# A change to a kernel

A Trainium2 kernel in raw Bass. Each change is traced through the code before it is run; then its result is given, and at the end why.

## The inputs

From the reference program:

~~~python
kernel_name = 'mk_macaron_d1_jaxref_r8_813a41'
~~~

The reference program's inputs, by name, type and shape:

~~~text
L0_attn_x: float32 [16, 512, 128]
L0_attn_Wq: float32 [128, 128]
L0_attn_bq: float32 [128]
L0_attn_Wk: float32 [128, 128]
L0_attn_bk: float32 [128]
L0_attn_Wv: float32 [128, 128]
L0_attn_bv: float32 [128]
L0_attn_Wo: float32 [128, 128]
L0_attn_bo: float32 [128]
L0_attn_head_mask: float32 [16]
L0_ffn_gate_w: float32 [8, 128]
L0_ffn_w_gate: float32 [8, 128, 176]
L0_ffn_w_up: float32 [8, 128, 176]
L0_ffn_w_down: float32 [8, 176, 128]
L0_ffn_sw_gate: float32 [128, 352]
L0_ffn_sw_up: float32 [128, 352]
L0_ffn_sw_down: float32 [352, 128]
~~~

## The kernel

This version passes the check below. Parts that the changes do not touch are left out, as marked.

~~~python
import concourse.bass as bass
from concourse import mybir
from contextlib import ExitStack
F32 = mybir.dt.float32
F32R = mybir.dt.float32r
BF16 = mybir.dt.bfloat16
ALU = mybir.AluOpType
ACT = mybir.ActivationFunctionType
AX = mybir.AxisListType
P = 128
D = 128
E, F, FS = 8, 176, 352
ROUTED, HID = E * F, E * F + FS
TILES = -(-HID // P)
RTILES = ROUTED // P
S = 512
NT = S // P
NB = 16
PARTS = 3
HEADS, HD = 16, 8
QUAD = 4
NQ = HEADS // QUAD
TILES_Q = QUAD * NT
COLS = 32
ROWS = PARTS * PARTS * HD
MAX_ROW = 96
EPS = 1e-5
TOPK_EPS = 1e-20
SCALE = 2.5
assert ROUTED % P == 0
def width(f):
    return min(P, HID - f * P)
class Turn:
    def __init__(self, j, k):
        self.j, self.k, self.par = j, k, k % 2
    def count(self, per, more=0):
        const = self.k * per + more
        return const if isinstance(self.j, int) else self.j * (2 * per) + const
    def half(self, per, more=0):
        const = (self.k // 2) * per + more
        return const if isinstance(self.j, int) else self.j * per + const
    def step(self, n):
        return Turn(self.j, self.k + n)
    def of(self, dram):
        return dram[self.k] if isinstance(self.j, int) else dram[self.j * 2 + self.k]
def need(eng, sem, value):
    if isinstance(value, int) and value <= 0:
        return
    eng.wait_ge(sem, value)
def all_batches(eng, batch):
    batch(Turn(0, 0), True, False)
    batch(Turn(0, 1), False, False)
    with eng.Fori(0, (NB - 4) // 2) as j:
        for k in (2, 3):
            batch(Turn(j, k), False, False)
    batch(Turn(0, NB - 2), False, False)
    batch(Turn(0, NB - 1), False, True)
def split(nc, eng, sem, high, low, full, base):
    nc.vector.tensor_copy(high, full).then_inc(sem, 1)
    eng.wait_ge(sem, base + 1)
    nc.vector.tensor_tensor(low, full, high.bitcast(F32), ALU.subtract).then_inc(sem, 1)
def setup(nc, dram, w):
    with ExitStack() as ctx:
        sb = lambda name, shape: ctx.enter_context(nc.sbuf_tensor(name, shape, F32))
        sem = lambda name: ctx.enter_context(nc.semaphore(name))
        gate, up = sb("gate_full", [P, HID]), sb("up_full", [P, HID])
        down = sb("down_full", [P, TILES, D])
        wq, wk = sb("wq_full", [P, D]), sb("wk_full", [P, D])
        selector = sb("selector_full", [PARTS * E, ROUTED])
        gate_loaded, up_loaded, down_loaded = sem("gate_loaded"), sem("up_loaded"), sem("down_loaded")
        attn_loaded, consts_loaded, done = sem("attn_loaded"), sem("consts_loaded"), sem("setup_done")
        block = ctx.enter_context(nc.Block())
        packs_cleared, pool_init = sem("packs_cleared"), sem("pool_init")
        full_rows = HID // P * P
        @block.sync
        def _(sp):
            for dst, routed, shared, loaded in ((gate, dram["w_gate"], dram["sw_gate"], gate_loaded),
                                                (up, dram["w_up"], dram["sw_up"], up_loaded)):
                sp.dma_start(dst[:, 0:ROUTED].rearrange("d (e f) -> d e f", e=E),
                             routed.rearrange("e d f -> d e f")).then_inc(loaded, 16)
                sp.dma_start(dst[:, ROUTED:HID], shared).then_inc(loaded, 16)
        @block.scalar
        def _(act):
            act.dma_start(down[:, 0:RTILES, :],
                          dram["w_down"].rearrange("e f d -> (e f) d").rearrange("(t p) d -> p t d", p=P)
                          ).then_inc(down_loaded, 16)
            act.dma_start(down[:, RTILES:TILES - 1, :],
                          dram["sw_down"][0:full_rows - ROUTED, :].rearrange("(t p) d -> p t d", p=P)
                          ).then_inc(down_loaded, 16)
            act.dma_start(down[0:width(TILES - 1), TILES - 1, :],
                          dram["sw_down"][full_rows - ROUTED:FS, :]).then_inc(down_loaded, 16)
            act.dma_start(w.gate_w[:], dram["gate_w_t"]).then_inc(consts_loaded, 16)
            act.dma_start(w.ident[:], dram["identity"]).then_inc(consts_loaded, 16)
            act.dma_start(w.rank[:], dram["rank"]).then_inc(consts_loaded, 16)
            act.dma_start(selector[:], dram["selector"]).then_inc(consts_loaded, 16)
            act.dma_start(wq[:], dram["wq_t"]).then_inc(attn_loaded, 16)
            act.dma_start(wk[:], dram["wk_t"]).then_inc(attn_loaded, 16)
            act.dma_start(w.wv[:], dram["wv_t"]).then_inc(attn_loaded, 16)
            act.dma_start(w.wo[:], dram["wo_t"]).then_inc(attn_loaded, 16)
            act.dma_start(w.bq[:], dram["bq"].rearrange("(p a) -> p a", a=1)).then_inc(attn_loaded, 16)
            act.dma_start(w.bk[:], dram["bk"].rearrange("(p a) -> p a", a=1)).then_inc(attn_loaded, 16)
            for dst, name in ((w.bv, "bv"), (w.bo, "bo"), (w.head_mask, "head_mask")):
                act.dma_start(dst[:], dram[name].rearrange("(a n) -> a n", a=1)
                              .to_broadcast([P, dram[name].shape[0]])).then_inc(attn_loaded, 16)
        @block.gpsimd
        def _(pool):
            starts = [(w.values[0][:], 1.0), (w.values[1][:], 1.0), (w.maxima[0][:], 0.0), (w.maxima[1][:], 0.0),
                      (w.zeros[:], 0.0)]
            for buffer in w.pack["k"]:
                starts += [(buffer[64:MAX_ROW, :, :].bitcast(F32), 0.0), (buffer[MAX_ROW:MAX_ROW + PARTS, :, :], 1.0)]
            for n, (buffer, value) in enumerate(starts):
                nc.gpsimd.memset(buffer, value).then_inc(pool_init, 1)
                pool.wait_ge(pool_init, n + 1)
        @block.vector
        def _(dve):
            for buffer in w.pack["q"]:
                nc.vector.memset(buffer[64:MAX_ROW, :, :].bitcast(F32), 0.0).then_inc(packs_cleared, 1)
            nc.vector.memset(w.minus_half[:], -0.5).then_inc(done, 1)
            nc.vector.memset(w.selector[:], 0.0).then_inc(done, 1)
            dve.wait_ge(done, 2)
            dve.wait_ge(consts_loaded, 64)
            nc.vector.tensor_copy(w.ident16[:], w.ident[:]).then_inc(done, 1)
            nc.vector.tensor_copy(w.selector[0:PARTS * E, :], selector[:]).then_inc(done, 1)
            dve.wait_ge(gate_loaded, 32)
            split(nc, dve, done, w.gate[0][:], w.gate[1][:], gate[:], 4)
            dve.wait_ge(up_loaded, 32)
            split(nc, dve, done, w.up[0][:], w.up[1][:], up[:], 6)
            dve.wait_ge(down_loaded, 48)
            last = width(TILES - 1)
            split(nc, dve, done, w.down[0][:, 0:TILES - 1, :], w.down[1][:, 0:TILES - 1, :],
                  down[:, 0:TILES - 1, :], 8)
            split(nc, dve, done, w.down[0][0:last, TILES - 1, :], w.down[1][0:last, TILES - 1, :],
                  down[0:last, TILES - 1, :], 10)
            dve.wait_ge(attn_loaded, 16 * 9)
            split(nc, dve, done, w.wq[0][:], w.wq[1][:], wq[:], 12)
            split(nc, dve, done, w.wk[0][:], w.wk[1][:], wk[:], 14)
            dve.wait_ge(done, 16)
class NormBuffers:
    def __init__(self, sb):
        self.stats = sb("stats", [P, NT, 6])
        self.mean_sum, self.mean_diff, self.m2 = sb("mean_sum", [P, NT]), sb("mean_diff", [P, NT]), sb("m2", [P, NT])
        self.mean, self.diff2, self.var_within = sb("mean", [P, NT]), sb("diff2", [P, NT]), sb("var_within", [P, NT])
        self.var_eps, self.rstd = sb("var_eps", [P, NT]), sb("rstd", [P, NT])
def normalisation(nc, dve, x_in, xn, n, x_in_loaded, stats_done, var_ready, rstd_ready, normed, xn_turned):
    V = nc.vector
    STEPS = 3
    def norm_stats(b):
        dve.wait_ge(x_in_loaded[b.par], b.half(16, 16))
        for t in range(NT):
            last = V.bn_stats(n.stats[:, t, :], x_in[b.par][:, t, :])
        last.then_inc(stats_done, 1)
# ... lines 152 to 166 left out
        need(dve, xn_turned, b.count(1))
        for t in range(NT):
            last = V.tensor_scalar(xn[:, t, :], x_in[b.par][:, t, :], n.mean[:, t:t + 1],
                                   n.rstd[:, t:t + 1], ALU.subtract, ALU.mult)
        last.then_inc(normed, 1)
    return norm_stats, norm_var, norm_apply
def ffn(nc, name, w, src, dst):
    LAG = 3
    RING = 4
    with ExitStack() as ctx:
        sb = lambda n, shape, dt=F32: ctx.enter_context(nc.sbuf_tensor(f"{name}_{n}", shape, dt))
        pb = lambda n, shape=(P, S): ctx.enter_context(nc.psum_tensor(f"{name}_{n}", list(shape), F32))
        sem = lambda n: ctx.enter_context(nc.semaphore(f"{name}_{n}"))
# ... lines 180 to 190 left out
        one = {n: sb(n, [P, NT]) for n in
               ("top", "first_rank", "top2", "second_rank", "total", "total_inv", "sum2", "sum2_eps", "sum2_inv")}
# ... lines 193 to 199 left out
        yt = sb("yt", [P, S])
        p_gate, p_up = pair(pb, "p_gate"), pair(pb, "p_up")
        p_spread = pb("p_spread")
        p_y = pair(pb, "p_y")
        p_prep = pb("p_prep")
        x_in_loaded, x_res_loaded, stored = pair(sem, "x_in_loaded"), pair(sem, "x_res_loaded"), pair(sem, "stored")
        zeroed = sem("zeroed")
        stats_done, var_ready, rstd_ready = sem("stats_done"), sem("var_ready"), sem("rstd_ready")
        normed, xn_turned, xt_copied = sem("normed"), sem("xn_turned"), sem("xt_copied")
        xt_high_ready, xt_low_ready = sem("xt_high_ready"), sem("xt_low_ready")
        logits_ready, z_ready, tanh_ready = sem("logits_ready"), sem("z_ready"), sem("tanh_ready")
        route_step = sem("route_step")
        combine_turned, combine_copied = sem("combine_turned"), sem("combine_copied")
        gate_ready, up_ready, spread_ready = sem("gate_ready"), sem("up_ready"), sem("spread_ready")
        silu_ready, gated_ready, weighted_ready = sem("silu_ready"), sem("gated_ready"), sem("weighted_ready")
        high_ready, low_ready, down_done = sem("high_ready"), sem("low_ready"), sem("down_done")
        y_copied, y_turned, out_ready = sem("y_copied"), sem("y_turned"), sem("out_ready")
        ROUTE_PARTS = (2, 3, 3, 3, 4, 3, 4, 4)
        ROUTE_STEPS = sum(ROUTE_PARTS)
# ... lines 219 to 222 left out
        block = ctx.enter_context(nc.Block())
        @block.sync
        def _(sp):
            def load_in(b):
                need(sp, normed, b.count(1, -1))
                sp.dma_start(x_in[b.par][:], b.of(src_b)).then_inc(x_in_loaded[b.par], 16)
            def batch(b, first, last):
                if not last:
                    load_in(b.step(1))
                need(sp, out_ready, b.count(1, -1))
                sp.dma_start(x_res[b.par][:], b.of(src_b)).then_inc(x_res_loaded[b.par], 16)
                if not first:
                    store(b.step(-1))
            def store(b):
                sp.wait_ge(out_ready, b.count(1, 1))
                sp.dma_start(b.of(dst_b), x_out[b.par][:]).then_inc(stored[b.par], 16)
            load_in(Turn(0, 0))
            all_batches(sp, batch)
            store(Turn(0, NB - 1))
            for par in range(2):
                sp.wait_ge(stored[par], 16 * NB // 2)
        @block.tensor
        def _(pe):
            def three(out, weights, high, low, start, stop):
                nc.tensor.matmul(out, weights[0], high, start=start, stop=False)
                nc.tensor.matmul(out, weights[1], high, start=False, stop=False)
                return nc.tensor.matmul(out, weights[0], low, start=False, stop=stop)
            def prep_transpose(b):
                pe.wait_ge(normed, b.count(1, 1))
                need(pe, combine_copied, b.count(1))
                for t in range(NT):
                    last = nc.tensor.transpose(p_prep[:, t * P:(t + 1) * P], xn[:, t, :], w.ident[:])
                last.then_inc(xn_turned, 1)
            def prep_logits(b):
                pe.wait_ge(xt_copied, b.count(1, 1))
                for t in range(NT):
                    last = nc.tensor.matmul(p_prep[:, t * E:(t + 1) * E], xt[:, t * P:(t + 1) * P],
                                            w.gate_w[:], start=True, stop=True)
                last.then_inc(logits_ready, 1)
# ... lines 262 to 276 left out
            def spread(b, f):
                need(pe, weighted_ready, b.count(RTILES, f))
                if f == 0:
                    pe.wait_ge(combine_copied, b.count(1, 1))
                nc.tensor.matmul(p_spread[:], w.selector[:, f * P:(f + 1) * P], combine_t[b.par][:],
                                 start=True, stop=True).then_inc(spread_ready, 1)
# ... lines 283 to 289 left out
            def final_transpose(b):
                pe.wait_ge(y_copied, b.count(1, 1))
                for t in range(NT):
                    last = nc.tensor.transpose(p_y[b.par][:, t * P:(t + 1) * P], yt[:, t * P:(t + 1) * P], w.ident[:])
                last.then_inc(y_turned, 1)
            def batch(b, first, last):
                pe.wait_ge(xt_low_ready, b.count(1, 1))
                for f in range(TILES):
                    gate_up(b, f)
                    if f >= LAG:
                        down(b, f - LAG)
                    elif not first:
                        down(b.step(-1), TILES + f - LAG)
                    if f < RTILES:
                        spread(b, f)
                    if f == 4 and not first:
                        final_transpose(b.step(-1))
                    if not last:
                        if f == 3:
                            prep_transpose(b.step(1))
                        if f == 4:
                            prep_logits(b.step(1))
                        if f == TILES - 1:
                            prep_combine(b.step(1))
# ... lines 314 to 323 left out
        def _(act):
            def xt_copy(b):
                act.wait_ge(xn_turned, b.count(1, 1))
                need(act, logits_ready, b.count(1))
                need(act, xt_low_ready, b.count(1))
                nc.scalar.activation(xt[:], p_prep[:], ACT.Copy).then_inc(xt_copied, 1)
            def xt_split(b):
                act.wait_ge(xt_copied, b.count(1, 1))
                need(act, up_ready, b.count(TILES, -TILES))
                nc.scalar.activation(xt_high[b.par][:], xt[:], ACT.Copy).then_inc(xt_high_ready, 1)
            def tanh(b):
                act.wait_ge(z_ready, b.count(1, 1))
                nc.scalar.activation(small["tanh"][:], small["z"][:], ACT.Tanh, scale=0.5).then_inc(tanh_ready, 1)
            def combine_copy(b):
                act.wait_ge(combine_turned, b.count(1, 1))
                need(act, spread_ready, b.count(RTILES, -RTILES))
                nc.scalar.activation(combine_t[b.par][0:PARTS * E, :], p_prep[:].bitcast(BF16)[0:PARTS * E, 0:S],
                                     ACT.Copy).then_inc(combine_copied, 1)
            def silu_tile(b, f):
                n = width(f)
                act.wait_ge(gate_ready, b.count(TILES, f + 1))
                need(act, gated_ready, b.count(TILES, f - 1))
                nc.scalar.activation(silu[f % 2][0:n, :], p_gate[f % 2][0:n, :], ACT.Silu).then_inc(silu_ready, 1)
            def high_tile(b, f):
                n, s = width(f), slot(b, f)
                if f < RTILES:
                    act.wait_ge(weighted_ready, b.count(RTILES, f + 1))
                else:
                    act.wait_ge(gated_ready, b.count(TILES, f + 1))
                need(act, down_done, b.count(TILES, f + 1 - RING))
                nc.scalar.activation(hid_high[s][0:n, :], hidden[s][0:n, :], ACT.Copy).then_inc(high_ready, 1)
            def y_copy(b):
                act.wait_ge(down_done, b.count(TILES, TILES))
                need(act, y_turned, b.count(1))
                nc.scalar.activation(yt[:], p_y[b.par][:], ACT.Copy).then_inc(y_copied, 1)
            def batch(b, first, last):
                for f in range(TILES):
                    silu_tile(b, f)
                    if f == 0 and not first:
                        combine_copy(b)
                    if f > 0:
                        high_tile(b, f - 1)
                    elif not first:
                        high_tile(b.step(-1), TILES - 1)
                    if f == 3 and not first:
                        y_copy(b.step(-1))
                    if not last:
                        if f == 3:
                            xt_copy(b.step(1))
                        if f == 4:
                            xt_split(b.step(1))
                        if f == 6:
                            tanh(b.step(1))
            xt_copy(Turn(0, 0))
            xt_split(Turn(0, 0))
            tanh(Turn(0, 0))
            combine_copy(Turn(0, 0))
            all_batches(act, batch)
            high_tile(Turn(0, NB - 1), TILES - 1)
            y_copy(Turn(0, NB - 1))
        @block.gpsimd
        def _(pool):
            def rstd_batch(b):
                pool.wait_ge(var_ready, b.count(1, 1))
                need(pool, normed, b.count(1))
                nc.gpsimd.tensor_tensor(norm.rstd[:], norm.var_eps[:], w.minus_half[:], ALU.pow).then_inc(rstd_ready, 1)
            def xt_rest(b):
                pool.wait_ge(xt_high_ready, b.count(1, 1))
                nc.gpsimd.tensor_tensor(xt_low[b.par][:], xt[:], xt_high[b.par][:].bitcast(F32),
                                        ALU.subtract).then_inc(xt_low_ready, 1)
            def low_tile(b, f):
                n, s = width(f), slot(b, f)
                pool.wait_ge(high_ready, b.count(TILES, f + 1))
                nc.gpsimd.tensor_tensor(hid_low[s][0:n, :], hidden[s][0:n, :],
                                        hid_high[s][0:n, :].bitcast(F32), ALU.subtract).then_inc(low_ready, 1)
            def batch(b, first, last):
                for f in range(TILES):
                    if f > 0:
                        low_tile(b, f - 1)
                    elif not first:
                        low_tile(b.step(-1), TILES - 1)
                    if not last:
                        if f == 1:
                            rstd_batch(b.step(1))
                        if f == 5:
                            xt_rest(b.step(1))
            for par in range(2):
                nc.gpsimd.memset(combine_t[par][:], 0.0).then_inc(zeroed, 1)
            rstd_batch(Turn(0, 0))
            xt_rest(Turn(0, 0))
            all_batches(pool, batch)
            low_tile(Turn(0, NB - 1), TILES - 1)
        @block.vector
        def _(dve):
            V = nc.vector
# ... lines 419 to 422 left out
            def route(b, part):
                z, rank = small["z"], w.rank
                done = [sum(ROUTE_PARTS[:part])]
                def step(instruction):
                    instruction.then_inc(route_step, 1)
                    done[0] += 1
                    dve.wait_ge(route_step, b.count(ROUTE_STEPS, done[0]))
                if part == 0:
                    dve.wait_ge(logits_ready, b.count(1, 1))
                    need(dve, tanh_ready, b.count(1))
                    step(V.tensor_reduce(one["top"][:], logits, AX.X, ALU.max))
                    V.tensor_tensor(z[:], logits, per_token(one["top"]), ALU.subtract).then_inc(z_ready, 1)
                    dve.wait_ge(z_ready, b.count(1, 1))
                    step(V.scalar_tensor_tensor(small["first_ranks"][:], z[:], 0.0, rank[:], ALU.is_equal, ALU.mult))
                if part == 1:
                    step(V.tensor_reduce(one["first_rank"][:], small["first_ranks"][:], AX.X, ALU.max))
                    step(V.tensor_tensor(small["first"][:], rank[:], per_token(one["first_rank"]), ALU.is_equal))
# ... lines 440 to 446 left out
                    step(V.tensor_tensor(small["second"][:], rank[:], per_token(one["second_rank"]), ALU.is_equal))
# ... lines 448 to 483 left out
            def weighted_tile(b, f):
                dve.wait_ge(gated_ready, b.count(TILES, f + 1))
                dve.wait_ge(spread_ready, b.count(RTILES, f + 1))
                need(dve, low_ready, b.count(TILES, f + 1 - RING))
                V.tensor_tensor(hidden[slot(b, f)][:], gated[f % 2][:], p_spread[:], ALU.mult).then_inc(weighted_ready, 1)
            def residual(b):
                dve.wait_ge(y_turned, b.count(1, 1))
                dve.wait_ge(x_res_loaded[b.par], b.half(16, 16))
                need(dve, stored[b.par], b.half(16))
                V.scalar_tensor_tensor(x_out[b.par][:], p_y[b.par][:].rearrange("p (t d) -> p t d", d=D), 0.5,
                                       x_res[b.par][:], ALU.mult, ALU.add).then_inc(out_ready, 1)
            def batch(b, first, last):
                for f in range(TILES):
                    if 0 < f <= RTILES:
                        weighted_tile(b, f - 1)
                    gated_tile(b, f)
                    if f == 5 and not first:
                        residual(b.step(-1))
                    if not last:
                        if f == 0:
                            norm_stats(b.step(1))
                        if f == 1:
                            norm_var(b.step(1))
                        if f == 2:
                            norm_apply(b.step(1))
                        if 5 <= f < 5 + len(ROUTE_PARTS):
                            route(b.step(1), f - 5)
# ... lines 511 to 518 left out
def attention(nc, w, src, dst):
    TILES_B = NQ * TILES_Q
    RING = 2 * QUAD
    PACK_DMA, MAX_DMA = 2 * PARTS * PARTS * 16, PARTS * 16
    inv_sqrt = 1.0 / HD ** 0.5
    with ExitStack() as ctx:
        sb = lambda n, shape, dt=F32: ctx.enter_context(nc.sbuf_tensor(f"attn_{n}", shape, dt))
        pb = lambda n: ctx.enter_context(nc.psum_tensor(f"attn_{n}", [P, S], F32))
        sem = lambda n: ctx.enter_context(nc.semaphore(f"attn_{n}"))
# ... lines 528 to 535 left out
        full = {o: sb(f"{o}_full", [P, S]) for o in "qk"}
        rest = {o: sb(f"{o}_rest", [P, S]) for o in "qk"}
        parts = {o: sb(f"{o}_parts", [P, PARTS, S], BF16) for o in "qk"}
        pack, values, maxima, zeros = w.pack, w.values, w.maxima, w.zeros
# ... lines 540 to 554 left out
        copied = {o: sem(f"{o}_copied") for o in "qk"}
        first, second, third = ({o: sem(f"{o}_{n}") for o in "qk"} for n in ("first", "second", "third"))
        rested = {o: sem(f"{o}_rested") for o in "qk"}
        v_ready = sem("v_ready")
        packed = pair(sem, "packed")
# ... lines 560 to 566 left out
        NORM_STEPS, MAX_STEPS = 3, 4
        src_b = src.rearrange("(b p t) d -> b p t d", p=P, t=NT)
        dst_b = dst.rearrange("(b p t) d -> b p t d", p=P, t=NT)
        def there(b, n=0):
            return not isinstance(b.j, int) or b.k + n < NB
        def quad(b, g):
            return b.step(g // NQ), g % NQ
        block = ctx.enter_context(nc.Block())
        @block.sync
        def _(sp):
            def load_in(b):
                need(sp, normed, b.count(1, -1))
                sp.dma_start(x_in[b.par][:], b.of(src_b)).then_inc(x_in_loaded[b.par], 16)
            def load_res(b):
                need(sp, bias_ready, b.count(1, -1))
                sp.dma_start(x_res[b.par][:], b.of(src_b)).then_inc(x_res_loaded[b.par], 16)
            def store(b):
                sp.wait_ge(out_ready, b.count(1, 1))
                sp.dma_start(b.of(dst_b), x_out[b.par][:]).then_inc(stored[b.par], 16)
            def pack_operands(b):
                for n, ready in enumerate((first, second, third)):
                    sp.wait_ge(ready["q"], b.count(1, 1))
                    for j in range(PARTS):
                        r = (n * PARTS + j) * HD
                        sp.dma_start(pack["q"][b.par][r:r + HD, :, :], parts["q"][:, n, :])\
                            .then_inc(packed[b.par], 16)
                    sp.wait_ge(ready["k"], b.count(1, 1))
                    for i in range(PARTS):
                        r = (i * PARTS + n) * HD
                        sp.dma_start(pack["k"][b.par][r:r + HD, :, :], parts["k"][:, n, :])\
                            .then_inc(packed[b.par], 16)
            def pack_max(b, g):
                sp.wait_ge(max_step, b.count(MAX_STEPS * NQ, MAX_STEPS * (g + 1)))
                for i in range(PARTS):
                    sp.dma_start(pack["q"][b.par][MAX_ROW + i:MAX_ROW + i + 1, g * QUAD:(g + 1) * QUAD, :],
                                 max_parts[g % 2][:, i, :]).then_inc(max_packed[g % 2], 16)
            def batch(b, is_first, is_last):
                load_res(b)
                if there(b, 2):
                    load_in(b.step(2))
                pack_max(b, 1)
                if there(b, 1):
                    pack_operands(b.step(1))
                pack_max(b, 2)
                if not is_first:
                    store(b.step(-1))
                pack_max(b, 3)
                if there(b, 1):
                    pack_max(b.step(1), 0)
            begin = Turn(0, 0)
            load_in(begin)
            load_in(begin.step(1))
            pack_operands(begin)
            pack_max(begin, 0)
            all_batches(sp, batch)
            store(Turn(0, NB - 1))
            for par in range(2):
                sp.wait_ge(stored[par], 16 * NB // 2)
        @block.tensor
        def _(pe):
            def quad_out(b, g):
                need(pe, norm_step, b.count(NORM_STEPS * NQ, NORM_STEPS * (g + 1)))
            def turn_x(b):
                pe.wait_ge(normed, b.count(1, 1))
                quad_out(b.step(-2), 2)
                for t in range(NT):
                    last = nc.tensor.transpose(p_x[:, t * P:(t + 1) * P], xn[:, t, :], w.ident[:])
                last.then_inc(xn_turned, 1)
# ... lines 635 to 652 left out
            def score_max(b, g, t, h):
                n = g * TILES_Q + t * QUAD + h
                need(pe, max_read, b.count(TILES_B, n + 1 - len(p_max)))
                nc.tensor.matmul(p_max[n % len(p_max)][:], pack["q"][b.par][0:MAX_ROW, g * QUAD + h, t * P:(t + 1) * P],
                                 pack["k"][b.par][0:MAX_ROW, g * QUAD + h, :], start=True, stop=True)\
                    .then_inc(max_tile, 1)
# ... lines 659 to 665 left out
            def times_values(b, g, t):
                m = g * NT + t
                pe.wait_ge(exp_ready, b.count(TILES_B, (m + 1) * QUAD))
                if t == 0:
                    need(pe, o_copied, b.count(NQ, g))
# ... lines 671 to 729 left out
            def maxima_of(b, g, t):
                if g == 0 and t == 0:
                    pe.wait_ge(packed[b.par], b.half(PACK_DMA, PACK_DMA))
                for h in range(QUAD):
                    score_max(b, g, t, h)
            def batch(b, is_first, is_last):
                for g in range(NQ):
                    ahead = quad(b, g + 2)
                    for t in range(NT):
                        if t == 0:
                            pe.wait_ge(max_packed[g % 2], b.count(MAX_DMA * NQ // 2, MAX_DMA * (g // 2 + 1)))
                            if g == 2 and there(ahead[0]):
                                pe.wait_ge(packed[ahead[0].par], ahead[0].half(PACK_DMA, PACK_DMA))
                        tiles = {"M": iter(range(QUAD)), "E": iter(range(QUAD))}
                        for half, ops in enumerate(("EMEM", "MEME")):
                            for op in ops:
                                h = next(tiles[op])
                                if op == "E":
                                    score_exp(b, g, t, h)
                                elif there(ahead[0]):
                                    score_max(*ahead, t, h)
                            if half == 0:
                                pieces(b, (g, t), is_first)
                            elif t > 0:
                                times_values(b, g, t - 1)
                            elif g > 0:
                                times_values(b, g - 1, NT - 1)
                            elif not is_first:
                                times_values(b.step(-1), NQ - 1, NT - 1)
# ... lines 759 to 804 left out
        def _(act):
            def x_copy(b):
                act.wait_ge(xn_turned, b.count(1, 1))
                need(act, projected["v"], b.count(1))
                need(act, xt_low_ready, b.count(1))
                nc.scalar.activation(xt[:], p_x[:], ACT.Copy).then_inc(xt_copied, 1)
            def x_high(b):
                act.wait_ge(xt_copied, b.count(1, 1))
                need(act, projected["k"], b.count(1))
                nc.scalar.activation(xt_high[:], xt[:], ACT.Copy).then_inc(xt_high_ready, 1)
            def operand(b, o, bias):
                act.wait_ge(projected[o], b.count(1, 1))
                need(act, third[o], b.count(1))
                nc.scalar.activation(full[o][:], p_x[:], ACT.Identity, bias=bias[:]).then_inc(copied[o], 1)
            def operand_first(b, o):
                act.wait_ge(copied[o], b.count(1, 1))
                need(act, packed[1 - b.par], b.step(-1).half(PACK_DMA, PACK_DMA)
                     if there_before(b) else 0)
                nc.scalar.activation(parts[o][:, 0, :], full[o][:], ACT.Copy).then_inc(first[o], 1)
            def there_before(b):
                return not isinstance(b.j, int) or b.k > 0
            def operand_second(b, o):
                act.wait_ge(rested[o], b.count(1, 1))
                nc.scalar.activation(parts[o][:, 1, :], rest[o][:], ACT.Copy).then_inc(second[o], 1)
            def negate_max(b, g):
                act.wait_ge(max_turned, b.count(NQ, g + 1))
                need(act, max_step, b.count(MAX_STEPS * NQ, MAX_STEPS * g))
                nc.scalar.activation(max_neg[:], p_x[0:TILES_Q, 0:P], ACT.Copy, scale=-1.0).then_inc(max_negated, 1)
            def exponential(b, g, t, h):
                n = g * TILES_Q + t * QUAD + h
                act.wait_ge(exp_tile, b.count(TILES_B, n + 1))
                need(act, pv_done, b.count(TILES_B // QUAD, n // QUAD - 1))
                nc.scalar.activation(exps[n % RING][:], p_exp[n % len(p_exp)][:], ACT.Exp, scale=inv_sqrt)\
                    .then_inc(exp_ready, 1)
            def copy_o(b, g):
                act.wait_ge(pv_done, b.count(TILES_B // QUAD, (g + 1) * NT))
                need(act, o_turned, b.count(NQ, g - 1))
                nc.scalar.activation(o_raw[g % 2][:], p_o[:], ACT.Copy).then_inc(o_copied, 1)
            def copy_ot(b):
                act.wait_ge(norm_turned, b.count(1, 1))
                need(act, out_projected, b.count(1))
                nc.scalar.activation(ot[:], p_x[:], ACT.Copy).then_inc(ot_copied, 1)
            def batch(b, is_first, is_last):
                for g in range(NQ):
                    for t in range(NT):
                        for h in range(QUAD):
                            exponential(b, g, t, h)
                            if h % 2:
                                pieces(b, (g, t, h // 2), is_first)
# ... lines 854 to 886 left out
            x_high(begin)
            for o, bias in (("q", w.bq), ("k", w.bk)):
                operand(begin, o, bias)
                operand_first(begin, o)
            for o in "qk":
                operand_second(begin, o)
            negate_max(begin, 0)
            x_copy(begin.step(1))
            x_high(begin.step(1))
            all_batches(act, batch)
            copy_o(end, NQ - 1)
            copy_ot(end)
        @block.gpsimd
        def _(pool):
            G = nc.gpsimd
            def rstd_batch(b):
                pool.wait_ge(var_ready, b.count(1, 1))
                need(pool, normed, b.count(1))
                G.tensor_tensor(norm.rstd[:], norm.var_eps[:], w.minus_half[:], ALU.pow).then_inc(rstd_ready, 1)
            def x_rest(b):
                pool.wait_ge(xt_high_ready, b.count(1, 1))
                G.tensor_tensor(xt_low[:], xt[:], xt_high[:].bitcast(F32), ALU.subtract).then_inc(xt_low_ready, 1)
            def operand_rest(b, o):
                pool.wait_ge(first[o], b.count(1, 1))
                G.tensor_tensor(rest[o][:], full[o][:], parts[o][:, 0, :], ALU.subtract).then_inc(rested[o], 1)
            def operand_third(b, o):
                pool.wait_ge(second[o], b.count(1, 1))
                G.tensor_tensor(parts[o][:, 2, :], rest[o][:], parts[o][:, 1, :], ALU.subtract).then_inc(third[o], 1)
            def split_max(b, g):
                out = max_parts[g % 2]
                at = lambda n: b.count(MAX_STEPS * NQ, MAX_STEPS * g + n)
                pool.wait_ge(max_negated, b.count(NQ, g + 1))
                need(pool, max_packed[g % 2], b.count(MAX_DMA * NQ // 2, MAX_DMA * (g // 2)))
                G.tensor_tensor(out[:, 0, :], max_neg[:], zeros[:], ALU.add).then_inc(max_step, 1)
                pool.wait_ge(max_step, at(1))
                G.tensor_tensor(max_rest[:], max_neg[:], out[:, 0, :], ALU.subtract).then_inc(max_step, 1)
                pool.wait_ge(max_step, at(2))
                G.tensor_tensor(out[:, 1, :], max_rest[:], zeros[:], ALU.add).then_inc(max_step, 1)
                pool.wait_ge(max_step, at(3))
                G.tensor_tensor(out[:, 2, :], max_rest[:], out[:, 1, :], ALU.subtract).then_inc(max_step, 1)
            def add_bias(b):
                pool.wait_ge(x_res_loaded[b.par], b.half(16, 16))
                need(pool, out_ready, b.count(1))
                G.tensor_tensor(x_bias[:], x_res[b.par][:], w.bo[:].unsqueeze(1).to_broadcast([P, NT, D]),
                                ALU.add).then_inc(bias_ready, 1)
            def batch(b, is_first, is_last):
                c = b.step(1)
                split_max(b, 1)
                if there(b, 2):
                    rstd_batch(b.step(2))
                if there(b, 1):
                    for part in (operand_rest, operand_third):
                        part(c, "q")
                        part(c, "k")
                split_max(b, 2)
                add_bias(b)
                split_max(b, 3)
                if there(b, 1):
                    split_max(c, 0)
                if there(b, 2):
                    x_rest(b.step(2))
            begin = Turn(0, 0)
            rstd_batch(begin)
            x_rest(begin)
            rstd_batch(begin.step(1))
            for part in (operand_rest, operand_third):
                part(begin, "q")
                part(begin, "k")
            split_max(begin, 0)
            x_rest(begin.step(1))
            all_batches(pool, batch)
        @block.vector
        def _(dve):
            V = nc.vector
# ... lines 961 to 995 left out
            def batch(b, is_first, is_last):
                for g in range(NQ):
                    ahead = quad(b, g + 2)
                    for t in range(NT):
                        for h in range(QUAD):
                            if there(ahead[0]):
                                take_max(*ahead, t, h)
                            if h % 2:
                                pieces(b, (g, t, h // 2), is_first)
# ... lines 1005 to 1035 left out
class Weights:
    def __init__(self, nc, ctx):
        sb = lambda name, shape, dt=F32: ctx.enter_context(nc.sbuf_tensor(name, shape, dt))
        both = lambda name, shape: [sb(f"{name}_high", shape, F32R), sb(f"{name}_low", shape, F32R)]
        self.gate, self.up = both("gate", [P, HID]), both("up", [P, HID])
        self.down = both("down", [P, TILES, D])
        self.wq, self.wk = both("wq", [P, D]), both("wk", [P, D])
        self.wv, self.wo = sb("wv", [P, D]), sb("wo", [P, D])
        self.bq, self.bk, self.bv, self.bo = sb("bq", [P, 1]), sb("bk", [P, 1]), sb("bv", [P, D]), sb("bo", [P, D])
        self.head_mask, self.gate_w = sb("head_mask", [P, HEADS]), sb("gate_w", [P, E])
        self.rank = sb("rank", [P, NT, E])
        self.ident, self.ident16 = sb("ident", [P, P]), sb("ident16", [P, P], BF16)
        self.selector = sb("selector", [P, ROUTED], BF16)
        self.minus_half = sb("minus_half", [P, NT])
        self.pack = {o: [sb(f"{o}_pack{i}", [P, HEADS, S], BF16) for i in range(2)] for o in "qk"}
        self.values = [sb(f"values{i}", [P, NT, HEADS, COLS]) for i in range(2)]
        self.maxima = [sb(f"maxima{i}", [P, P]) for i in range(2)]
        self.zeros = sb("zeros", [TILES_Q, P])
def program(nc, dram, out):
    after_ffn = nc.dram_tensor("after_ffn", [NB * S, D], F32, kind="Internal").ap()
    after_attn = nc.dram_tensor("after_attn", [NB * S, D], F32, kind="Internal").ap()
    with ExitStack() as ctx:
        w = Weights(nc, ctx)
        setup(nc, dram, w)
        x = dram["x"].rearrange("b s d -> (b s) d")
        y = out.rearrange("b s d -> (b s) d")
        ffn(nc, "ffn1", w, x, after_ffn)
        attention(nc, w, after_ffn, after_attn)
        ffn(nc, "ffn2", w, after_attn, y)
def kernel(**inputs):
    import numpy as np
    import concourse.bacc as bacc
    from concourse.bass_utils import run_bass_kernel_spmd
    data = {k.replace("L0_attn_", "").replace("L0_ffn_", ""): np.asarray(v) for k, v in inputs.items()}
    arrays = {k: data[k] for k in ("x", "bq", "bk", "bv", "bo", "head_mask", "w_gate", "w_up", "w_down",
                                   "sw_gate", "sw_up", "sw_down")}
    by_d = lambda a: a.reshape(-1, HEADS, HD).swapaxes(1, 2).reshape(a.shape)
    arrays |= {"bq": by_d(data["bq"]), "bk": by_d(data["bk"])}
    arrays |= {"wq_t": by_d(data["Wq"].T), "wk_t": by_d(data["Wk"].T), "wv_t": data["Wv"].T, "wo_t": data["Wo"].T,
               "gate_w_t": data["gate_w"].T}
    arrays["identity"] = np.eye(P, dtype=np.float32)
    arrays["rank"] = np.ascontiguousarray(np.broadcast_to(np.arange(E, 0, -1, dtype=np.float32), (P, NT, E)))
    expert = np.arange(ROUTED) // F
    arrays["selector"] = (np.arange(PARTS * E)[:, None] % E == expert[None, :]).astype(np.float32)
    arrays = {f"in_{k}": np.ascontiguousarray(a) for k, a in arrays.items()}
    nc = bacc.Bacc("TRN2", target_bir_lowering=False, num_devices=1)
    dram = {k[3:]: nc.dram_tensor(k, a.shape, mybir.dt.from_np(a.dtype), kind="ExternalInput").ap()
            for k, a in arrays.items()}
    out = nc.dram_tensor("out", (NB, S, D), F32, kind="ExternalOutput").ap()
    program(nc, dram, out)
    result = run_bass_kernel_spmd(nc, [arrays], core_ids=[0])
    return result.results[0]["out"]
~~~

## The check

Each version is built for the chip and then run in the instruction-level simulator with its race detector on. The run must end, and the outputs must be finite and agree with the reference within bounds. A version can fail by a data race, a semaphore race, a deadlock, NaN or inf, wrong values, a read of memory that it has not written, or a refusal by the build. The simulator fills memory that was never written with NaN and refuses most reads of bytes that still belong to an earlier tile. The race detector takes semaphore waits and drains, with what follows from them, as order. Queue order serves between TensorE's matmuls and transposes, except in the row-tile case below; on another engine it does not order a compute instruction's write after an earlier compute instruction's read, whatever the distance. It also counts as data races, when nothing orders them, two engines on one PSUM bank and 32-partition quadrant, reads included; two matmuls from different row tiles of one tiling mode into one bank and quadrant; and two Pool instructions in which different Q7 cores both read or both write the same 16 partitions, the cores being counted from each operand's start partition. A wait on an engine's compute instruction covers its earlier compute instructions. Most reads of SBUF or PSUM bytes last written under another tensor's name are refused, padding included.

## Change 1, to the kernel above

~~~diff
--- before.py
+++ after.py
@@ -55,10 +55,6 @@
             batch(Turn(j, k), False, False)
     batch(Turn(0, NB - 2), False, False)
     batch(Turn(0, NB - 1), False, True)
-def split(nc, eng, sem, high, low, full, base):
-    nc.vector.tensor_copy(high, full).then_inc(sem, 1)
-    eng.wait_ge(sem, base + 1)
-    nc.vector.tensor_tensor(low, full, high.bitcast(F32), ALU.subtract).then_inc(sem, 1)
 def setup(nc, dram, w):
     with ExitStack() as ctx:
         sb = lambda name, shape: ctx.enter_context(nc.sbuf_tensor(name, shape, F32))
@@ -68,10 +64,18 @@
         wq, wk = sb("wq_full", [P, D]), sb("wk_full", [P, D])
         selector = sb("selector_full", [PARTS * E, ROUTED])
         gate_loaded, up_loaded, down_loaded = sem("gate_loaded"), sem("up_loaded"), sem("down_loaded")
-        attn_loaded, consts_loaded, done = sem("attn_loaded"), sem("consts_loaded"), sem("setup_done")
+        qk_loaded, attn_loaded, consts_loaded = sem("qk_loaded"), sem("attn_loaded"), sem("consts_loaded")
+        selector_cleared, high_done, low_done = sem("selector_cleared"), sem("high_done"), sem("low_done")
         block = ctx.enter_context(nc.Block())
-        packs_cleared, pool_init = sem("packs_cleared"), sem("pool_init")
         full_rows = HID // P * P
+        last = width(TILES - 1)
+        splits = [(gate_loaded, 32, gate[:], w.gate[0][:], w.gate[1][:]),
+                  (up_loaded, 32, up[:], w.up[0][:], w.up[1][:]),
+                  (down_loaded, 48, down[:, 0:TILES - 1, :], w.down[0][:, 0:TILES - 1, :], w.down[1][:, 0:TILES - 1, :]),
+                  (down_loaded, 48, down[0:last, TILES - 1, :], w.down[0][0:last, TILES - 1, :],
+                   w.down[1][0:last, TILES - 1, :]),
+                  (qk_loaded, 32, wq[:], w.wq[0][:], w.wq[1][:]),
+                  (qk_loaded, 32, wk[:], w.wk[0][:], w.wk[1][:])]
         @block.sync
         def _(sp):
             for dst, routed, shared, loaded in ((gate, dram["w_gate"], dram["sw_gate"], gate_loaded),
@@ -79,6 +83,18 @@
                 sp.dma_start(dst[:, 0:ROUTED].rearrange("d (e f) -> d e f", e=E),
                              routed.rearrange("e d f -> d e f")).then_inc(loaded, 16)
                 sp.dma_start(dst[:, ROUTED:HID], shared).then_inc(loaded, 16)
+            sp.dma_start(wq[:], dram["wq_t"]).then_inc(qk_loaded, 16)
+            sp.dma_start(wk[:], dram["wk_t"]).then_inc(qk_loaded, 16)
+            sp.dma_start(w.gate_w[:], dram["gate_w_t"]).then_inc(attn_loaded, 16)
+            sp.dma_start(w.rank[:], dram["rank"]).then_inc(attn_loaded, 16)
+            sp.dma_start(w.wv[:], dram["wv_t"]).then_inc(attn_loaded, 16)
+            sp.dma_start(w.wo[:], dram["wo_t"]).then_inc(attn_loaded, 16)
+            sp.dma_start(w.bq[:], dram["bq"].rearrange("(p a) -> p a", a=1)).then_inc(attn_loaded, 16)
+            sp.dma_start(w.bk[:], dram["bk"].rearrange("(p a) -> p a", a=1)).then_inc(attn_loaded, 16)
+            for dst, name in ((w.bv, "bv"), (w.bo, "bo"), (w.head_mask, "head_mask")):
+                sp.dma_start(dst[:], dram[name].rearrange("(a n) -> a n", a=1)
+                             .to_broadcast([P, dram[name].shape[0]])).then_inc(attn_loaded, 16)
+            sp.wait_ge(attn_loaded, 16 * 9)
         @block.scalar
         def _(act):
             act.dma_start(down[:, 0:RTILES, :],
@@ -87,54 +103,26 @@
             act.dma_start(down[:, RTILES:TILES - 1, :],
                           dram["sw_down"][0:full_rows - ROUTED, :].rearrange("(t p) d -> p t d", p=P)
                           ).then_inc(down_loaded, 16)
-            act.dma_start(down[0:width(TILES - 1), TILES - 1, :],
-                          dram["sw_down"][full_rows - ROUTED:FS, :]).then_inc(down_loaded, 16)
-            act.dma_start(w.gate_w[:], dram["gate_w_t"]).then_inc(consts_loaded, 16)
+            act.dma_start(down[0:last, TILES - 1, :], dram["sw_down"][full_rows - ROUTED:FS, :]
+                          ).then_inc(down_loaded, 16)
             act.dma_start(w.ident[:], dram["identity"]).then_inc(consts_loaded, 16)
-            act.dma_start(w.rank[:], dram["rank"]).then_inc(consts_loaded, 16)
             act.dma_start(selector[:], dram["selector"]).then_inc(consts_loaded, 16)
-            act.dma_start(wq[:], dram["wq_t"]).then_inc(attn_loaded, 16)
-            act.dma_start(wk[:], dram["wk_t"]).then_inc(attn_loaded, 16)
-            act.dma_start(w.wv[:], dram["wv_t"]).then_inc(attn_loaded, 16)
-            act.dma_start(w.wo[:], dram["wo_t"]).then_inc(attn_loaded, 16)
-            act.dma_start(w.bq[:], dram["bq"].rearrange("(p a) -> p a", a=1)).then_inc(attn_loaded, 16)
-            act.dma_start(w.bk[:], dram["bk"].rearrange("(p a) -> p a", a=1)).then_inc(attn_loaded, 16)
-            for dst, name in ((w.bv, "bv"), (w.bo, "bo"), (w.head_mask, "head_mask")):
-                act.dma_start(dst[:], dram[name].rearrange("(a n) -> a n", a=1)
-                              .to_broadcast([P, dram[name].shape[0]])).then_inc(attn_loaded, 16)
-        @block.gpsimd
-        def _(pool):
-            starts = [(w.values[0][:], 1.0), (w.values[1][:], 1.0), (w.maxima[0][:], 0.0), (w.maxima[1][:], 0.0),
-                      (w.zeros[:], 0.0)]
-            for buffer in w.pack["k"]:
-                starts += [(buffer[64:MAX_ROW, :, :].bitcast(F32), 0.0), (buffer[MAX_ROW:MAX_ROW + PARTS, :, :], 1.0)]
-            for n, (buffer, value) in enumerate(starts):
-                nc.gpsimd.memset(buffer, value).then_inc(pool_init, 1)
-                pool.wait_ge(pool_init, n + 1)
+            for loaded, value, full, high, _ in splits:
+                act.wait_ge(loaded, value)
+                nc.scalar.activation(high, full, ACT.Copy).then_inc(high_done, 1)
         @block.vector
         def _(dve):
-            for buffer in w.pack["q"]:
-                nc.vector.memset(buffer[64:MAX_ROW, :, :].bitcast(F32), 0.0).then_inc(packs_cleared, 1)
-            nc.vector.memset(w.minus_half[:], -0.5).then_inc(done, 1)
-            nc.vector.memset(w.selector[:], 0.0).then_inc(done, 1)
-            dve.wait_ge(done, 2)
-            dve.wait_ge(consts_loaded, 64)
-            nc.vector.tensor_copy(w.ident16[:], w.ident[:]).then_inc(done, 1)
-            nc.vector.tensor_copy(w.selector[0:PARTS * E, :], selector[:]).then_inc(done, 1)
-            dve.wait_ge(gate_loaded, 32)
-            split(nc, dve, done, w.gate[0][:], w.gate[1][:], gate[:], 4)
-            dve.wait_ge(up_loaded, 32)
-            split(nc, dve, done, w.up[0][:], w.up[1][:], up[:], 6)
-            dve.wait_ge(down_loaded, 48)
-            last = width(TILES - 1)
-            split(nc, dve, done, w.down[0][:, 0:TILES - 1, :], w.down[1][:, 0:TILES - 1, :],
-                  down[:, 0:TILES - 1, :], 8)
-            split(nc, dve, done, w.down[0][0:last, TILES - 1, :], w.down[1][0:last, TILES - 1, :],
-                  down[0:last, TILES - 1, :], 10)
-            dve.wait_ge(attn_loaded, 16 * 9)
-            split(nc, dve, done, w.wq[0][:], w.wq[1][:], wq[:], 12)
-            split(nc, dve, done, w.wk[0][:], w.wk[1][:], wk[:], 14)
-            dve.wait_ge(done, 16)
+            nc.vector.memset(w.minus_half[:], -0.5)
+            nc.vector.memset(w.selector[:], 0.0).then_inc(selector_cleared, 1)
+            for n, (_, _, full, high, low) in enumerate(splits):
+                dve.wait_ge(high_done, n + 1)
+                nc.vector.tensor_tensor(low, full, high.bitcast(F32), ALU.subtract).then_inc(low_done, 1)
+                if n == 0:
+                    dve.wait_ge(consts_loaded, 32)
+                    nc.vector.tensor_copy(w.ident16[:], w.ident[:])
+                    dve.wait_ge(selector_cleared, 1)
+                    nc.vector.tensor_copy(w.selector[0:PARTS * E, :], selector[:])
+            dve.wait_ge(low_done, len(splits))
 class NormBuffers:
     def __init__(self, sb):
         self.stats = sb("stats", [P, NT, 6])
@@ -170,7 +158,7 @@
                                    n.rstd[:, t:t + 1], ALU.subtract, ALU.mult)
         last.then_inc(normed, 1)
     return norm_stats, norm_var, norm_apply
-def ffn(nc, name, w, src, dst):
+def ffn(nc, name, w, src, dst, clears=()):
     LAG = 3
     RING = 4
     with ExitStack() as ctx:
@@ -203,7 +191,7 @@
         p_y = pair(pb, "p_y")
         p_prep = pb("p_prep")
         x_in_loaded, x_res_loaded, stored = pair(sem, "x_in_loaded"), pair(sem, "x_res_loaded"), pair(sem, "stored")
-        zeroed = sem("zeroed")
+        zeroed, cleared = sem("zeroed"), sem("cleared")
         stats_done, var_ready, rstd_ready = sem("stats_done"), sem("var_ready"), sem("rstd_ready")
         normed, xn_turned, xt_copied = sem("normed"), sem("xn_turned"), sem("xt_copied")
         xt_high_ready, xt_low_ready = sem("xt_high_ready"), sem("xt_low_ready")
@@ -402,11 +390,18 @@
                         low_tile(b, f - 1)
                     elif not first:
                         low_tile(b.step(-1), TILES - 1)
+                    if isinstance(b.j, int) and to_clear:
+                        need(pool, low_ready, b.count(TILES, f))
+                        buffer, value = to_clear.pop(0)
+                        nc.gpsimd.memset(buffer, value).then_inc(cleared, 1)
+                        pool.wait_ge(cleared, len(clears) - len(to_clear))
                     if not last:
                         if f == 1:
                             rstd_batch(b.step(1))
                         if f == 5:
                             xt_rest(b.step(1))
+            to_clear = list(clears)
+            assert len(clears) <= 4 * TILES
             for par in range(2):
                 nc.gpsimd.memset(combine_t[par][:], 0.0).then_inc(zeroed, 1)
             rstd_batch(Turn(0, 0))
@@ -571,6 +566,11 @@
             return not isinstance(b.j, int) or b.k + n < NB
         def quad(b, g):
             return b.step(g // NQ), g % NQ
+        def pack_operand(eng, b, o, n):
+            eng.wait_ge((first, second, third)[n][o], b.count(1, 1))
+            for m in range(PARTS):
+                r = (n * PARTS + m if o == "q" else m * PARTS + n) * HD
+                eng.dma_start(pack[o][b.par][r:r + HD, :, :], parts[o][:, n, :]).then_inc(packed[b.par], 16)
         block = ctx.enter_context(nc.Block())
         @block.sync
         def _(sp):
@@ -583,18 +583,6 @@
             def store(b):
                 sp.wait_ge(out_ready, b.count(1, 1))
                 sp.dma_start(b.of(dst_b), x_out[b.par][:]).then_inc(stored[b.par], 16)
-            def pack_operands(b):
-                for n, ready in enumerate((first, second, third)):
-                    sp.wait_ge(ready["q"], b.count(1, 1))
-                    for j in range(PARTS):
-                        r = (n * PARTS + j) * HD
-                        sp.dma_start(pack["q"][b.par][r:r + HD, :, :], parts["q"][:, n, :])\
-                            .then_inc(packed[b.par], 16)
-                    sp.wait_ge(ready["k"], b.count(1, 1))
-                    for i in range(PARTS):
-                        r = (i * PARTS + n) * HD
-                        sp.dma_start(pack["k"][b.par][r:r + HD, :, :], parts["k"][:, n, :])\
-                            .then_inc(packed[b.par], 16)
             def pack_max(b, g):
                 sp.wait_ge(max_step, b.count(MAX_STEPS * NQ, MAX_STEPS * (g + 1)))
                 for i in range(PARTS):
@@ -606,7 +594,9 @@
                     load_in(b.step(2))
                 pack_max(b, 1)
                 if there(b, 1):
-                    pack_operands(b.step(1))
+                    for n in range(PARTS):
+                        pack_operand(sp, b.step(1), "q", n)
+                        pack_operand(sp, b.step(1), "k", n)
                 pack_max(b, 2)
                 if not is_first:
                     store(b.step(-1))
@@ -616,7 +606,8 @@
             begin = Turn(0, 0)
             load_in(begin)
             load_in(begin.step(1))
-            pack_operands(begin)
+            for n in range(PARTS):
+                pack_operand(sp, begin, "q", n)
             pack_max(begin, 0)
             all_batches(sp, batch)
             store(Turn(0, NB - 1))
@@ -890,6 +881,8 @@
                 operand_first(begin, o)
             for o in "qk":
                 operand_second(begin, o)
+            for n in range(PARTS):
+                pack_operand(act, begin, "k", n)
             negate_max(begin, 0)
             x_copy(begin.step(1))
             x_high(begin.step(1))
@@ -1051,6 +1044,15 @@
         self.values = [sb(f"values{i}", [P, NT, HEADS, COLS]) for i in range(2)]
         self.maxima = [sb(f"maxima{i}", [P, P]) for i in range(2)]
         self.zeros = sb("zeros", [TILES_Q, P])
+    def attention_starts(self):
+        starts = [(v[:, t, :, :], 1.0) for v in self.values for t in range(NT)]
+        starts += [(m[:], 0.0) for m in self.maxima] + [(self.zeros[:], 0.0)]
+        for o in "qk":
+            for pack in self.pack[o]:
+                starts += [(pack[64:MAX_ROW, h:h + QUAD, :].bitcast(F32), 0.0) for h in range(0, HEADS, QUAD)]
+        for pack in self.pack["k"]:
+            starts += [(pack[MAX_ROW:MAX_ROW + PARTS, h:h + 2, :], 1.0) for h in range(0, HEADS, 2)]
+        return starts
 def program(nc, dram, out):
     after_ffn = nc.dram_tensor("after_ffn", [NB * S, D], F32, kind="Internal").ap()
     after_attn = nc.dram_tensor("after_attn", [NB * S, D], F32, kind="Internal").ap()
@@ -1059,7 +1061,7 @@
         setup(nc, dram, w)
         x = dram["x"].rearrange("b s d -> (b s) d")
         y = out.rearrange("b s d -> (b s) d")
-        ffn(nc, "ffn1", w, x, after_ffn)
+        ffn(nc, "ffn1", w, x, after_ffn, w.attention_starts())
         attention(nc, w, after_ffn, after_attn)
         ffn(nc, "ffn2", w, after_attn, y)
 def kernel(**inputs):
~~~

### Trace

1. The hunks in order.
- `split` is removed.
- `setup` gains `qk_loaded`, `selector_cleared`, `high_done`, `low_done` and a `splits` list of six; `done`, `packs_cleared`, `pool_init` go.
- SP takes the `wq`, `wk` loads (`qk_loaded`) and nine loads on `attn_loaded`, then waits for 144.
- ScalarE keeps `down`, `ident`, `selector` loads and writes the F32R high parts; the Pool block goes; VectorE writes the low parts.
- `ffn` gains `clears` and semaphore `cleared`; Pool issues one memset per tile outside the loop.
- `pack_operand` replaces `pack_operands`; batch 0 q packs issue from SP, k packs from ScalarE, all on `packed[0]`.
- `attention_starts` lists the memsets; `ffn1` receives them.

2. Setup counts. `gate_w`, `rank`, `wv`, `wo`, `bq`, `bk`, `bv`, `bo`, `head_mask` are nine DMAs: 144, matching `sp.wait_ge(attn_loaded, 16 * 9)`. `qk_loaded` totals 32, `consts_loaded` 32 (`ident`, `selector`), `down_loaded` 48, gate and up 32 each. Every wait asks for the full total, so no partial count meets it.

3. Splits. ScalarE waits on `loaded`, then copies `full` to `high`, incrementing `high_done`. VectorE's `wait_ge(high_done, n + 1)` orders its read of `high`, and through ScalarE's wait its read of `full`. Is F32R legal as an activation output? The Trainium skill does not say; the kernel's own `xt_split` writes `xt_high` by the same Copy, and `xt_rest` reads it with `.bitcast(F32)`, but its dtype line is left out, so this stays a small build risk. `last = width(13)`: HID = 1408 + 352 = 1760, TILES = 14, last = 96; the two `down` slices are disjoint.

4. VectorE neighbours. `w.selector` memset then partial copy: ordered by `dve.wait_ge(selector_cleared, 1)`. The `ident16` copy follows `consts_loaded` 32. `minus_half` memset and both copies carry no increment; `dve.wait_ge(low_done, 6)` is on a later VectorE instruction, and the check counts such a wait as covering earlier ones. Readers sit in later blocks. With the Pool block gone, only `pool_init` self-waits vanish.

5. Clears, count. Values 2×4 = 8, maxima 2, zeros 1, zero rows 4 packs × 4 = 16, one rows 2 × 8 = 16: 43 ≤ 56. At trace time the batches with integer `j` are k = 0, 1, 14, 15: 14 + 14 + 14 + 1 = 43. All are issued, the last at batch 15, f = 0. After each pop `len(clears) - len(to_clear)` equals the memsets issued: 1 first, 29 at batch 14 f = 0, 43 last. The loop body adds none, so the constants hold. For `ffn2` `to_clear` is empty.

6. The new wait `need(pool, low_ready, b.count(TILES, f))`. Batch 0, f = 0: value 0, skipped. Batch 0, f = 1: `low_tile(b, 0)` has just been issued, value 1. Batch 1, f = 0: `low_tile(b.step(-1), 13)` is the 14th, value 14. Batch 14, f = 5: 196 + 5 = 201 issued. Pool alone increments `low_ready`, always before the wait: no deadlock.

7. Pool against Pool, before each memset. The check refuses two unordered Pool instructions where different cores both read or both write the same 16 partitions, cores counted from each operand's start. The Trainium skill, GPSIMD Engine Reference, warns that consecutive Pool instructions are no barrier between cores. For every f > 0, and f = 0 past batch 0, the `low_ready` wait covers all earlier Pool work, including `rstd_batch` and `xt_rest` issued before that `low_tile`. Batch 0, f = 0 has no such wait: the memset of `values[0][:, 0, :, :]` runs beside `xt_rest`. Both start at partition 0, so core k writes partitions 16k to 16k+15 in each, on different bytes. No conflict.

8. Pool against Pool, after each memset. `pool.wait_ge(cleared, ...)` holds the next instruction. The shifted memsets, starts 64 and 96, are entries 12 to 43, all with both waits: entry 12 is batch 0, f = 11, wait `low_ready` ≥ 11. Entry 43 is followed by its wait before `low_tile(b, 0)`.

9. Shapes and coverage. `pack[64:96, h:h+4, :]` is 4×512 bf16 per partition; as F32 it is 4×256, offset h·1024 bytes, aligned. Rows 64 to 95 of all 16 heads are covered for q and k, both parities; rows 96 to 98 of k in pairs of heads, 8 pieces. ROWS = 72, so DMAs fill rows 0 to 71, memsets 72 to 95, `pack_max` q rows 96 to 98. The coverage equals the removed memsets, under the same `Weights` names. The printed `ffn` lines do not touch these tensors, and the memsets complete before Pool leaves the block through the last `cleared` wait. Attention starts in a later `nc.Block()`, the boundary that also carries `after_ffn`.

10. `pack_operand` rows. q: (3n + m)·8; k: (3m + n)·8; the removed code used the same expressions. The steady-state order q, k per n is unchanged, with the same waits.

11. Batch 0 on `packed[0]`. Nine SP DMAs and nine ScalarE DMAs give 288 = PACK_DMA. PE waits `b.half(PACK_DMA, PACK_DMA)` = 288. `operand_first` of batch 1 waits `packed[0]` ≥ 288. Can later increments fill it? Batch 2's packs need `first` ≥ 3, which follows `operand_first` of batches 1 and 2 on ScalarE, after that wait. The Trainium skill, DMA: Bandwidth & Descriptors, warns of partial counts; only the full 288 is waited for. Whether the build accepts one semaphore from two HWDGE queues, the Trainium skill does not say.

12. Deadlock at ScalarE's k packs? It waits `first["k"]` ≥ 1 and `second["k"]` ≥ 1, its own activations, then `third["k"]` ≥ 1. Pool's preamble: `rstd_batch(begin)`, `x_rest(begin)`, `rstd_batch(begin.step(1))`, rest q, k, third q, k. `operand_second` already needed `rested`, past the second `rstd_batch`; `operand_third` needs only `second`. So `third["k"]` arrives. `negate_max(begin, 0)` needs `max_turned`, which follows `score_max`, which needs `packed[0]` = 288; the k DMAs are issued before it. SP's `pack_max(begin, 0)` follows its q packs. No cycle.

13. Reads of `parts["k"]` by ScalarE's DMAs follow the semaphore of each writer. The next write, batch 1 `operand_first`, waits for 288; `operand_second` and `operand_third` follow from it through `rested` and `second`. PE and VectorE preamble lines and `pieces` are left out.

14. No fault follows from the printed lines. The riskiest new access is the Pool memset at partition 64 or 96 among `low_tile` instructions, closed by `need(pool, low_ready, b.count(TILES, f))` before and `pool.wait_ge(cleared, ...)` after. Residual risks are the shared `packed[0]` across two queues and the F32R activation output. The forecast is a pass.

Verdict before the run: it passes the check (chance of passing: 80 in 100).

### Result

The version passed the check.

## Why change 1 passed

A near version failed with a data race:

~~~text
RaceCondition: Serialization hazard (Pool instruction with Q7 core 4 writing SBUF partitions 64-79 then Pool instruction with Q7 core 0 writing SBUF partitions 64-79): the earlier instruction is Pool instruction #33 and engine Pool is only synchronized with Pool instructions through #32 when the current instruction issues; two Q7 cores both reading, or both writing, the same 16 SBUF partitions at the same time can corrupt data and hang the Pool engine (seen on trn2 hardware). Make the Pool engine wait for the earlier instruction's completion before it issues the current one.
Earlier instruction:
[cut]
~~~

From that version to this one:

~~~diff
--- before.py
+++ after.py
@@ -391,4 +391,9 @@
                     elif not first:
                         low_tile(b.step(-1), TILES - 1)
+                    if isinstance(b.j, int) and to_clear:
+                        need(pool, low_ready, b.count(TILES, f))
+                        buffer, value = to_clear.pop(0)
+                        nc.gpsimd.memset(buffer, value).then_inc(cleared, 1)
+                        pool.wait_ge(cleared, len(clears) - len(to_clear))
                     if not last:
                         if f == 1:
@@ -396,8 +401,4 @@
                         if f == 5:
                             xt_rest(b.step(1))
-                    if isinstance(b.j, int) and to_clear:
-                        buffer, value = to_clear.pop(0)
-                        nc.gpsimd.memset(buffer, value).then_inc(cleared, 1)
-                        pool.wait_ge(cleared, len(clears) - len(to_clear))
             to_clear = list(clears)
             assert len(clears) <= 4 * TILES
~~~

The fragile place is the Pool memsets moved into `ffn1`, among `low_tile`, `rstd_batch` and `xt_rest`. The message states the rule: two Q7 cores must not write the same 16 partitions unordered. The Trainium skill, GPSIMD Engine Reference, agrees that consecutive Pool instructions are no barrier between cores.

Cores count from the operand's start. A memset on `pack[64:MAX_ROW, h:h + QUAD, :]` has core 0 write partitions 64-79, while `low_tile`, starting at partition 0, has core 4 write them.

In the near version the memset ended the tile step with no wait before it. `pool.wait_ge(cleared, ...)` ordered only what came after. The first memset starting at 64 is entry 12 (8 + 2 + 1 come before it), at batch 0, f = 11. The message does not name the pair; #33 is likely `low_tile(b, 10)`, issued just before and not waited for.

Here `need(pool, low_ready, b.count(TILES, f))` waits for that `low_tile` (value 11) and so covers all earlier Pool work. The memset also moved ahead of `rstd_batch` and `xt_rest`, so no unwaited Pool instruction lies between the wait and the memset. In the kernel before the change, `pool.wait_ge(pool_init, n + 1)` after each memset, in a block with no other Pool work, gave this order. A chip run is not run.

The trace in hindsight. Steps 7 and 8 decided it: entry 12 at batch 0, f = 11 is held by `low_ready` ≥ 11 before and `cleared` after; the near version had only the wait after. The counts recheck: 43 clears, 144, 288, 201. The result settles two doubts for build and simulator only: the F32R activation output (step 3) and `packed[0]` incremented from the SP and ScalarE queues (step 11). Step 3 leaned on the left-out dtype of `xt_high`. Step 9 rested on block boundaries and on left-out `ffn` lines. Steps 12 and 13 rested on left-out PE and VectorE preambles.

To carry over. When a Pool instruction whose operand starts at a nonzero partition is placed among Pool instructions starting at partition 0, and different Q7 cores would both read or both write the same 16 partitions, check that a wait or an explicit drain orders it after the earlier Pool instructions, and the later ones after it.
